# A change to a kernel

A Trainium2 kernel in raw Bass. Each change is traced through the code before it is run; then its result is given, and at the end why.

## The kernel

This version passes the check below. Parts that the changes do not touch are left out, as marked.

~~~python
from contextlib import ExitStack
import concourse.bass as bass
from concourse import mybir
ALU = mybir.AluOpType
ACT = mybir.ActivationFunctionType
AX_X = mybir.AxisListType.X
F32 = mybir.dt.float32
F32R = mybir.dt.float32r
I32 = mybir.dt.int32
U32 = mybir.dt.uint32
BF16 = mybir.dt.bfloat16
EPS = 1e-5
SLOPE = 0.01
def build_program(nc, x_in, ln_params, wq, wk, wv, wo, bo, w1, w2, router_wT, router_b, expert_wT, expert_b, out):
    NBATCH, T, D = x_in.shape
    L = wq.shape[0]
    FF = w1.shape[2]
    E = router_wT.shape[1]
    H = 8
    DH = D // H
    P = 128
    NT = T // P
    HALF = T // 2
    NC = FF // P
    NF = 2 * NC
    assert NBATCH == 4 and D == P and NT == 8 and NC == 4 and E == 8
    with ExitStack() as ctx:
        def sb(name, shape, dt=F32):
            return ctx.enter_context(nc.sbuf_tensor(name, shape, dt))
        def ps(name, shape):
            return ctx.enter_context(nc.psum_tensor(name, shape, F32))
        def sem(name):
            return ctx.enter_context(nc.semaphore(name))
        psT = ps("psT", [P, T])
        psM = ps("psM", [P, T])
        psY = ps("psY", [P, HALF])
        psS = ps("psS", [P, HALF])
        psH = ps("psH", [P, 2, HALF])
        xraw = sb("xraw", [P, NBATCH, T])
        X = sb("X", [P, NBATCH, T])
        gate = sb("gate", [P, NBATCH, T])
        wq_all = sb("wq_all", [P, L, D])
        wk_all = sb("wk_all", [P, L, D])
        wv_all = sb("wv_all", [P, L, D])
        wo_all = sb("wo_all", [P, L, D])
        w1_all = sb("w1_all", [P, L, FF])
        w2_all = sb("w2_all", [P, L, NC, D])
        lnp = sb("lnp", [P, 4, L])
        lns = sb("lns", [P, 4])
        bo_row = sb("bo_row", [1, L, D])
        wk_s = sb("wk_s", [P, D])
        wv_s = sb("wv_s", [P, D])
        w1_hi = sb("w1_hi", [P, NC, P], F32R)
        w1_lo = sb("w1_lo", [P, NC, P], F32R)
        ident = sb("ident", [P, P])
        head_mask = sb("head_mask", [P, P])
        ones = sb("ones", [P, P])
        eighth = sb("eighth", [1, P])
        minus_half = sb("minus_half", [P, NT])
        rank = sb("rank", [P, E])
        st = sb("st", [P, 4, NT, 6])
        sdiff = sb("sdiff", [P, 4, NT])
        sdev = sb("sdev", [P, 4, NT])
        negmean = sb("negmean", [P, 4, NT])
        veps = sb("veps", [P, 4, NT])
        rstd = sb("rstd", [P, 4, NT])
        shift = sb("shift", [P, 4, NT])
        xh1 = sb("xh1", [P, 2, T])
        xnT = sb("xnT", [P, T])
        negkmax = sb("negkmax", [P, 2])
        ksum = sb("ksum", [P, 2])
        krec = sb("krec", [P, 1])
        expk = sb("expk", [P, T])
        expkT = sb("expkT", [P, T])
        qmax = sb("qmax", [P, NT * H])
        qsum = sb("qsum", [P, NT * H])
        qrec = sb("qrec", [P, NT * H])
        qe = sb("qe", [P, T])
        qsm = sb("qsm", [P, T])
        qsmT = sb("qsmT", [P, T])
        gT = sb("gT", [P, D])
        ctxT = sb("ctxT", [P, D])
        mix = sb("mix", [P, D])
        bvm = sb("bvm", [P, D])
        bias_row = sb("bias_row", [P, D])
        xh2 = sb("xh2", [P, T])
        xn2 = sb("xn2", [P, T])
        xn2_hi = sb("xn2_hi", [P, T], F32R)
        xn2_lo = sb("xn2_lo", [P, T], F32R)
        hsl = sb("hsl", [P, 2, HALF])
        hid = sb("hid", [P, NC, HALF])
        last_hi = sb("last_hi", [P, T], F32R)
        last_lo = sb("last_lo", [P, T], F32R)
        rwT = sb("rwT", [P, E])
        rb_bc = sb("rb_bc", [P, E])
        lg = sb("lg", [P, NT, E])
        lmax = sb("lmax", [P, NT])
        eq = sb("eq", [P, NT, E])
        lmax2 = sb("lmax2", [P, NT])
        le = sb("le", [P, NT, E])
        lsum = sb("lsum", [P, NT])
        TT = NBATCH * NT
        SLOTS = TT + E
        GROUP = 4
        NGROUP = SLOTS // GROUP
        LOOPED = (1, 4)
        top_weight = sb("top_weight", [P, TT])
        onehot = sb("onehot", [P, TT, E], BF16)
        earlier = sb("earlier", [P, P], BF16)
        earlier_f = sb("earlier_f", [P, P])
        every = sb("every", [P, P], BF16)
        ones256 = sb("ones256", [P, TT * E])
        tile_row = sb("tile_row", [P, SLOTS], I32)
        tile_row_f = sb("tile_row_f", [P, SLOTS])
        in_tile = sb("in_tile", [P, E, TT])
        running = sb("running", [P, E, TT])
        count = sb("count", [P, E])
        count_neg = sb("count_neg", [P, E], I32)
        pad_int = sb("pad_int", [P, E], I32)
        pad = sb("pad", [P, E])
        pad_run = sb("pad_run", [P, E])
        pad_before = sb("pad_before", [P, E])
        first_row = sb("first_row", [P, E])
        place = sb("place", [P, TT, E])
        row = sb("row", [P, TT])
        row_index = sb("row_index", [P, TT], U32)
        begun = sb("begun", [P, SLOTS, E])
        tile_expert_f = sb("tile_expert_f", [P, SLOTS])
        tile_expert = sb("tile_expert", [P, SLOTS], I32)
        expert_all = sb("expert_all", [P, E, 2 * D])
        zeros = sb("zeros", [P, T])
        xs = sb("xs", [P, GROUP, D])
        xsT = sb("xsT", [P, GROUP * P])
        wb = sb("wb", [P, GROUP, 2 * D])
        ys = sb("ys", [P, GROUP, D])
        sorted_x = nc.dram_tensor("sorted_x", [SLOTS * P, D], F32).ap()
        sorted_y = nc.dram_tensor("sorted_y", [SLOTS * P, D], F32).ap()
        expert_rows = nc.dram_tensor("expert_rows", [E, P, 2 * D], F32).ap()
        WARM_UP = 64
        def expert_tokens(b):
            return hid[:, 2 * (b % 2):2 * (b % 2) + 2, :].rearrange("p c t -> p (c t)")
        def turned_in(l, j):
            if isinstance(l, int):
                return 3 * (l - 1) + j if l >= 1 and j < 3 and 3 * (l - 1) + j < NGROUP else None
            return 3 * l + (j - 3) if j < 3 else None
        def applied_in(l, j):
            return turned_in(l, j - 1) if j >= 1 else None
        S = {}
        def sig(name):
            if name not in S:
                S[name] = sem(name)
            return S[name]
        def wait(eng, name, value):
            if isinstance(value, int) and value <= 0:
                return
            eng.wait_ge(sig(name), value)
        def parts(f):
            if isinstance(f, int) and f == 4 * L - 1:
                return last_hi[:, :], last_lo[:, :]
            return xn2_hi[:, :], xn2_lo[:, :]
        def emptying(n, k):
            return isinstance(n, int) and n == 4 * L + k
        def tile(a, t):
            return a[:, t * P:(t + 1) * P]
        def by_head(a):
            return a.rearrange("p (g d) -> p g d", d=DH)
        def over_head(a):
            return a.unsqueeze(2).broadcast_to([P, NT * H, DH])
        def xb(a, b, lo=0, n=T):
            if isinstance(b, int):
                return a[:, b, lo:lo + n]
            return a[:, :, :].rearrange("p b t -> p (b t)")[:, bass.ds(b * T + lo, n)]
        def of_layer(a, l, lo, n):
            flat = a[:, :, :, :].rearrange("p l c d -> p (l c d)") if len(a.shape) == 4 \
                else a[:, :, :].rearrange("p l d -> p (l d)")
            w = flat.shape[1] // L
            if isinstance(l, int):
                return flat[:, l * w + lo:l * w + lo + n]
            return flat[:, bass.ds(l * w + lo, n)]
        def param(k, l):
            if isinstance(l, int):
                return lnp[:, k, l:l + 1]
            return lnp[:, k, bass.ds(l, 1)]
        def slots(eng, slot):
            for j in range(4):
                slot(0, j)
            with eng.Fori(*LOOPED) as l:
                for j in range(4):
                    slot(l, j)
            for l in range(LOOPED[1], L):
                for j in range(4):
                    slot(l, j)
            for j in range(2):
                slot(L, j)
        def items(l, j):
            def there(lag):
                if isinstance(l, int):
                    n = 4 * l + j - lag
                    return 0 <= n < 4 * L
                return True
            return (there(0), l), (there(1), l if j >= 1 else l - 1), (there(2), l if j >= 2 else l - 1)
        def norm1_next(l, j):
            n = 4 * l + j
            return not isinstance(n, int) or n + 1 < 4 * L
        block = ctx.enter_context(nc.Block())
        @block.sync
        def _(sp):
            sp.dma_start(xraw[:, 0, :], x_in[0].rearrange("(p t) d -> p (t d)", p=P)) \
                .then_inc(sig("x_first_loaded"), 16)
            for b in range(1, NBATCH):
                sp.dma_start(xraw[:, b, :], x_in[b].rearrange("(p t) d -> p (t d)", p=P)) \
                    .then_inc(sig("x_loaded"), 16)
            for l in range(L):
                sp.dma_start(wk_all[:, l, :], wk[l]).then_inc(sig("attn_loaded"), 16)
                sp.dma_start(wq_all[:, l, :], wq[l]).then_inc(sig("attn_loaded"), 16)
                sp.dma_start(wv_all[:, l, :], wv[l]).then_inc(sig("attn_loaded"), 16)
                sp.dma_start(wo_all[:, l, :], wo[l]).then_inc(sig("attn_loaded"), 16)
                sp.dma_start(w1_all[:, l, :], w1[l]).then_inc(sig("ffn_loaded"), 16)
                sp.dma_start(w2_all[:, l, :, :], w2[l].rearrange("(p c) d -> p c d", c=NC)) \
                    .then_inc(sig("ffn_loaded"), 16)
            sp.dma_start(expert_all[:, :, 0:D], expert_wT).then_inc(sig("expert_loaded"), 16)
            sp.dma_start(expert_all[:, :, D:2 * D],
                         expert_b.rearrange("(a e) d -> a e d", a=1).broadcast_to([P, E, D])) \
                .then_inc(sig("expert_loaded"), 16)
            sp.wait_ge(sig("zeros_ready"), 1)
            rows = sorted_x.rearrange("(p r) d -> p (r d)", p=P)
            for k in range(SLOTS // NT):
                sp.dma_start(rows[:, k * T:(k + 1) * T], zeros[:, :]).then_inc(sig("rows_zeroed"), 16)
            sp.wait_ge(sig("expert_loaded"), 32)
            sp.dma_start(expert_rows.rearrange("e p c -> p e c"), expert_all[:, :, :]) \
                .then_inc(sig("sorted_rows_out"), 16)
            def rows_of(a, g):
                a = a.rearrange("(g s p) d -> p g s d", s=GROUP, p=P)
                a = a[:, g:g + 1, :, :] if isinstance(g, int) else a[:, bass.ds(g, 1), :, :]
                return a.rearrange("p g s d -> p (g s) d")
            def slot(l, j):
                g = applied_in(l, j)
                if g is not None:
                    sp.wait_ge(sig("ys_ready"), g + 1)
                    sp.dma_start(rows_of(sorted_y, g), ys[:, :, :]).then_inc(sig("sorted_rows_out"), 16)
                g = turned_in(l, j)
                if g is not None:
                    sp.dma_start(xs[:, :, :], rows_of(sorted_x, g)).then_inc(sig("sorted_loaded"), 16)
                    for k in range(GROUP):
                        at = tile_expert[0:1, g * GROUP + k:g * GROUP + k + 1] if isinstance(g, int)                             else tile_expert[0:1, bass.ds(g * GROUP + k, 1)]
                        e = sp.value_load(at, min_val=0, max_val=E - 1)
                        sp.dma_start(wb[:, k, :], expert_rows[bass.ds(e, 1), :, :].rearrange("a p c -> p (a c)"))                             .then_inc(sig("sorted_loaded"), 16)
            sp.wait_ge(sig("sorted_rows_out"), 16)
            sp.wait_ge(sig("scattered"), 16 * TT)
            sp.wait_ge(sig("tile_expert_ready"), 1)
            slots(sp, slot)
            for b in range(NBATCH - 1):
                sp.wait_ge(sig("out_ready"), b + 1)
                sp.dma_start(out[b].rearrange("(p t) d -> p (t d)", p=P), xraw[:, b, :]) \
                    .then_inc(sig("stored"), 16)
            for half in range(2):
                sp.wait_ge(sig("last_out_ready"), half + 1)
                cols = slice(half * HALF, (half + 1) * HALF)
                sp.dma_start(out[NBATCH - 1].rearrange("(p t) d -> p (t d)", p=P)[:, cols],
                             xraw[:, NBATCH - 1, cols]).then_inc(sig("stored"), 16)
            sp.wait_ge(sig("stored"), 16 * (NBATCH + 1))
        @block.tensor
        def _(pe):
            def transposes(dst, src):
                for t in range(NT):
                    last = nc.tensor.transpose(tile(dst, t), tile(src, t), ident[:, :])
                return last
            def split_product(dst, hi_w, lo_w, hi_x, lo_x):
                nc.tensor.matmul(dst, hi_w, hi_x, start=True, stop=False)
                nc.tensor.matmul(dst, lo_w, hi_x, start=False, stop=False)
                return nc.tensor.matmul(dst, hi_w, lo_x, start=False, stop=True)
            def normalised_tiles(b):
                pe.wait_ge(sig("x0_ready"), b + 1)
                wait(pe, "xn0T_ready", b)
                transposes(psH[:, :, :].rearrange("p a t -> p (a t)"), X[:, b, :]).then_inc(sig("t0_done"), 1)
            def logits(b):
                pe.wait_ge(sig("router_loaded"), 32)
                pe.wait_ge(sig("xn0T_ready"), b + 1)
                wait(pe, "lg_ready", b)
                for t in range(NT):
                    lo = (b * NT + t) * E
                    last = nc.tensor.matmul(psY[:, lo:lo + E], tile(expert_tokens(b), t), rwT[:, :],
                                            start=True, stop=True)
                last.then_inc(sig("logits_done"), 1)
            def ranks():
                pe.wait_ge(sig("onehot_ready"), NBATCH)
                pe.wait_ge(sig("earlier_ready"), 1)
                pe.wait_ge(sig("ones_ready"), 1)
                chosen = onehot[:, :, :].rearrange("p t e -> p (t e)")
                nc.tensor.matmul(psY[:, 0:TT * E], earlier[:, :], chosen, start=True, stop=True)
                nc.tensor.matmul(psY[:, TT * E:2 * TT * E], every[:, :], chosen, start=True, stop=True) \
                    .then_inc(sig("ranks_done"), 1)
            def route_step(n, i):
                if n == 0 and i in (1, 3, 6):
                    normalised_tiles((1, 3, 6).index(i))
                if n == 0 and i in (2, 4, 7):
                    logits((2, 4, 7).index(i))
                if n == 1 and i == 0:
                    normalised_tiles(3)
                if n == 1 and i == 1:
                    logits(3)
                if n == 1 and i == 6:
                    ranks()
            def turn_rows(g):
                pe.wait_ge(sig("sorted_loaded"), 16 * (GROUP + 1) * (g + 1))
                for k in range(GROUP):
                    last = nc.tensor.transpose(psS[:, k * P:(k + 1) * P], xs[:, k, :], ident[:, :])
                last.then_inc(sig("xs_turned"), 1)
            def apply_expert(g):
                pe.wait_ge(sig("xsT_ready"), g + 1)
                for k in range(GROUP):
                    last = nc.tensor.matmul(psS[:, k * P:(k + 1) * P], tile(xsT, k), wb[:, k, 0:D], start=True, stop=True)
                last.then_inc(sig("ys_done"), 1)
# ... lines 314 to 316 left out
            def w1_step(f, i):
                half, c = i // NC, i % NC
                if isinstance(f, int) and f == 0 and i < 2:
                    pe.wait_ge(sig("xn0T_ready"), NBATCH)
                if c == 0:
                    pe.wait_ge(sig("xn2_lo_ready"), 2 * f + half + 1)
                wait(pe, "hid_ready", NF * f + i - 1)
                cols = slice(half * HALF, (half + 1) * HALF)
                hi, lo = parts(f)
                split_product(psH[:, i % 2, :], w1_hi[:, c, :], w1_lo[:, c, :], hi[:, cols], lo[:, cols]) \
                    .then_inc(sig("h_done"), 1)
            def w2_step(f, l, i):
                c = i % NC
                pe.wait_ge(sig("hid_ready"), NF * f + i + 1)
                if isinstance(f, int) and f == 0 and i == 0:
                    pe.wait_ge(sig("row_ready"), 1)
                if c == 0:
                    wait(pe, "y_added", 2 * f + i // NC)
                for t in range(4):
                    last = nc.tensor.matmul(tile(psY, t), tile(hid[:, i % NC, :], t), of_layer(w2_all, l, c * D, D),
                                            start=(c == 0 and t == 0), stop=(c == NC - 1), skip_group_check=True)
                if c == NC - 1:
                    last.then_inc(sig("y_done"), 1)
            def norm2_transposes(n, attn):
                if attn:
                    wait(pe, "xh2_ready", NT * n)
                    pe.wait_ge(sig("qsmT_ready"), n + 1)
                else:
                    pe.wait_ge(sig("xh2_ready"), NT * (n - 1) + 4)
                    pe.wait_ge(sig("xh2b_ready"), 1)
                transposes(psT, xh2).then_inc(sig("t2_done"), 1)
            def slot(l, j):
                (attn, _), (norm2, _), (ffn, lf) = items(l, j)
                n = 4 * l + j
                f = n - 2
                def ffn_step(i):
                    if ffn:
# ... lines 354 to 357 left out
                        if i >= 2:
                            w2_step(f, lf, i - 2)
                    elif attn:
                        route_step(n, i)
                    if i == 2 and applied_in(l, j) is not None:
                        apply_expert(applied_in(l, j))
                    if i == 8 and turned_in(l, j) is not None:
                        turn_rows(turned_in(l, j))
                ffn_step(0)
# ... lines 367 to 395 left out
                if attn:
                    pe.wait_ge(sig("expkT_ready"), n + 1)
                    wait(pe, "mix_ready", n)
                    if applied_in(l, j) is not None:
                        pe.wait_ge(sig("ys_ready"), applied_in(l, j) + 1)
                    pe.wait_ge(sig("bias_ready"), l + 1)
# ... lines 402 to 443 left out
            transposes(psT, xh1[:, 0, :]).then_inc(sig("t1_done"), 1)
            slots(pe, slot)
        @block.scalar
        def _(act):
# ... lines 448 to 452 left out
            def normalise_input(b):
                act.wait_ge(sig("in_shift"), b + 1)
                for t in range(NT):
                    last = nc.scalar.activation(xb(X, b, t * P, P), xb(xraw, b, t * P, P), ACT.Identity,
                                                bias=shift[:, 2 + b % 2, t:t + 1], scale=rstd[:, 2 + b % 2, t:t + 1])
                last.then_inc(sig("x0_ready"), 1)
            def feature_major(b):
                act.wait_ge(sig("t0_done"), b + 1)
                wait(act, "logits_done", b - 1)
                nc.scalar.activation(expert_tokens(b), psH[:, :, :].rearrange("p a t -> p (a t)"), ACT.Copy) \
                    .then_inc(sig("xn0T_ready"), 1)
            def router_exponentials(b):
                act.wait_ge(sig("lsub_ready"), b + 1)
                nc.scalar.activation(le[:, :, :], lg[:, :, :], ACT.Exp).then_inc(sig("lexp_ready"), 1)
# ... lines 467 to 479 left out
            def rows_by_feature(g):
                act.wait_ge(sig("xs_turned"), g + 1)
                nc.scalar.activation(xsT[:, :], psS[:, :], ACT.Copy).then_inc(sig("xsT_ready"), 1)
# ... lines 483 to 485 left out
            for k in range(4):
                nc.scalar.activation(tile(xh1[:, 0, :], k), xb(X, 0, k * P, P), ACT.Identity,
                                     bias=shift[:, 0, k:k + 1], scale=rstd[:, 0, k:k + 1]) \
                    .then_inc(sig("xh1a_ready"), 1)
            def silu(b):
                act.wait_ge(sig("weighted"), b + 1)
                nc.scalar.activation(gate[:, b, :], gate[:, b, :], ACT.Silu).then_inc(sig("gate_ready"), 1)
            def slot(l, j):
                (attn, _), (norm2, _), (ffn, _) = items(l, j)
                n = 4 * l + j
                f = n - 2
                def slope(i):
                    if ffn:
                        act.wait_ge(sig("h_done"), NF * f + i + 1)
                        nc.scalar.activation(hsl[:, i % 2, :], psH[:, i % 2, :], ACT.Copy, scale=SLOPE) \
                            .then_inc(sig("hsl_ready"), 1)
                    elif attn:
                        route_step(n, i)
                def normalise(norm, tiles):
                    if not (norm2, norm1_next(l, j))[norm == 0]:
                        return
                    if tiles.start == 0 and norm == 0:
                        act.wait_ge(sig("ln1_shift"), n + 2)
                        wait(act, "g_done", n)
                    elif tiles.start == 0:
                        wait(act, "ln2_shift", n)
                        wait(act, "t2_done", n - 1)
                    dst = xh1[:, (j + 1) % 2, :] if norm == 0 else xh2
                    batch = (j + 1) % 4 if norm == 0 else (j - 1) % 4
                    for t in tiles:
                        nc.scalar.activation(tile(dst, t), xb(X, batch, t * P, P), ACT.Identity,
                                             bias=shift[:, norm, t:t + 1], scale=rstd[:, norm, t:t + 1]) \
                            .then_inc(sig(("xh1a_ready", "xh2_ready")[norm]), 1)
                def feature_major_norm2():
                    act.wait_ge(sig("t2_done"), n)
                    wait(act, "xn2_lo_ready", 2 * (n - 1))
                    if j == 1:
                        act.wait_ge(sig("ln2_staged"), l + 1)
                    nc.scalar.activation(xn2[:, :], psT[:, :], ACT.Identity, bias=lns[:, 3:4], scale=lns[:, 2:3]) \
                        .then_inc(sig("xn2_ready"), 1)
# ... lines 526 to 544 left out
                if emptying(n, 0):
                    silu(0)
                else:
                    normalise(1, range(0, 2))
                if attn:
# ... lines 550 to 555 left out
                slope(4)
                normalise(1, range(0, 4) if emptying(n, 0) else range(2, 8 if ffn else 5))
                slope(5)
                if not ffn:
# ... lines 560 to 569 left out
                if norm2 and attn:
                    feature_major_norm2()
                if turned_in(l, j) is not None:
                    rows_by_feature(turned_in(l, j))
            slots(act, slot)
        @block.vector
        def _(dve):
            def tile_statistics(norm, name, src, tiles=range(NT)):
                for t in tiles:
                    last = nc.vector.bn_stats(st[:, norm, t, :], src(t))
                last.then_inc(sig(name + "_st"), 1)
            def token_statistics(norm, name, st_count, count):
# ... lines 582 to 587 left out
                nc.vector.tensor_tensor(sdiff[:, norm, :], sdiff[:, norm, :], sdiff[:, norm, :], ALU.mult)
                nc.vector.tensor_scalar(negmean[:, norm, :], negmean[:, norm, :], -0.5, None, ALU.mult)
                nc.vector.tensor_scalar(sdev[:, norm, :], sdev[:, norm, :], 1.0 / D, EPS, ALU.mult, ALU.add) \
                    .then_inc(sig(name + "_sq"), 1)
# ... lines 592 to 594 left out
            def input_statistics(b, half):
                tile_statistics(2 + b % 2, "in", lambda t: xb(xraw, b, t * P, P), range(4 * half, 4 * half + 4))
            def input_variances(b):
                wait(dve, "x0_ready", b - 1)
                token_statistics(2 + b % 2, "in", 2 * b + 2, b + 1)
# ... lines 600 to 624 left out
            def top_weights(b):
                dve.wait_ge(sig("lexp_ready"), b + 1)
                nc.vector.tensor_reduce(lsum[:, :], le[:, :, :], AX_X, ALU.add).then_inc(sig("lsum_ready"), 1)
                dve.wait_ge(sig("lsum_ready"), b + 1)
                nc.vector.reciprocal(top_weight[:, b * NT:(b + 1) * NT], lsum[:, :]).then_inc(sig("top_weight_ready"), 1)
            def places():
                def after(step):
                    dve.wait_ge(sig("place_step"), step)
                def whole(a):
                    return a[:, :, :].rearrange("p a b -> p (a b)")
                last_of = running[:, :, TT - 1]
                dve.wait_ge(sig("ranks_done"), 1)
                dve.wait_ge(sig("ones_ready"), 1)
                nc.vector.tensor_copy(in_tile[:, :, :],
                                      psY[:, TT * E:2 * TT * E].rearrange("p (t e) -> p e t", e=E)) \
                    .then_inc(sig("place_step"), 1)
                after(1)
                nc.vector.tensor_tensor_scan(whole(running), ones256[:, :], whole(in_tile), 0.0, ALU.mult, ALU.add) \
                    .then_inc(sig("place_step"), 1)
                after(2)
                nc.vector.tensor_copy(count[:, 0:1], running[:, 0, TT - 1:TT])
                nc.vector.tensor_tensor(count[:, 1:E], running[:, 1:E, TT - 1], running[:, 0:E - 1, TT - 1],
                                        ALU.subtract).then_inc(sig("place_step"), 1)
                after(3)
                nc.vector.tensor_scalar(count_neg[:, :], count[:, :], -1.0, None, ALU.mult) \
                    .then_inc(sig("place_step"), 1)
                nc.vector.tensor_tensor(first_row[:, :], last_of, count[:, :], ALU.subtract) \
                    .then_inc(sig("place_step"), 1)
                after(5)
                nc.vector.tensor_scalar(pad_int[:, :], count_neg[:, :], P - 1, None, ALU.bitwise_and) \
                    .then_inc(sig("place_step"), 1)
                after(6)
# ... lines 657 to 666 left out
                nc.vector.tensor_tensor(running[:, :, :], running[:, :, :],
                                        pad_before[:, :].unsqueeze(2).broadcast_to([P, E, TT]), ALU.add) \
                    .then_inc(sig("place_step"), 1)
                nc.vector.tensor_tensor(first_row[:, :], first_row[:, :], pad_before[:, :], ALU.add) \
                    .then_inc(sig("place_step"), 1)
                after(12)
                nc.vector.tensor_tensor(place[:, :, :], running[:, :, :].rearrange("p e t -> p t e"),
                                        psY[:, 0:TT * E].rearrange("p (t e) -> p t e", e=E), ALU.add) \
                    .then_inc(sig("place_step"), 1)
                dve.wait_ge(sig("tile_row_ready"), 1)
# ... lines 677 to 688 left out
                nc.vector.tensor_copy(row_index[:, :], row[:, :]).then_inc(sig("row_ready"), 1)
                nc.vector.tensor_scalar(tile_expert[:, :], tile_expert_f[:, :], -1.0, None, ALU.add) \
                    .then_inc(sig("tile_expert_ready"), 1)
            def route_step(n, i):
                if n == 0 and i in (2, 4, 6):
                    route((2, 4, 6).index(i))
                if n == 0 and i in (3, 5, 7):
                    top_weights((3, 5, 7).index(i))
                if n == 1 and i == 1:
                    route(3)
                if n == 1 and i == 2:
                    top_weights(3)
                if n == 1 and i == 6:
                    places()
            def expert_bias(g):
                dve.wait_ge(sig("ys_done"), g + 1)
                dve.wait_ge(sig("sorted_rows_out"), 16 * (g + 1))
                nc.vector.tensor_tensor(ys[:, :, :], psS[:, :].rearrange("p (k d) -> p k d", d=D), wb[:, :, D:2 * D],
                                        ALU.add).then_inc(sig("ys_ready"), 1)
            def normalise_rest(item, batch, par):
                dve.wait_ge(sig("ln1_shift"), item + 1)
                wait(dve, "g_done", item - 1)
                for t in range(4, 8):
                    last = nc.vector.tensor_scalar(tile(xh1[:, par, :], t), xb(X, batch, t * P, P),
                                                   rstd[:, 0, t:t + 1], shift[:, 0, t:t + 1], ALU.mult, ALU.add)
                last.then_inc(sig("xh1b_ready"), 1)
            def norm1_half(batch, half):
                tile_statistics(0, "ln1", lambda t: xb(X, batch, t * P, P), range(4 * half, 4 * half + 4))
            dve.wait_ge(sig("x_first_loaded"), 16)
            input_statistics(0, 0)
# ... lines 719 to 746 left out
            def stage_w1(l):
                wait(dve, "h_done", NF * (4 * l))
                nc.vector.tensor_copy(w1_hi[:, :, :],
                                      of_layer(w1_all, l, 0, FF).rearrange("p (m c) -> p c m", c=NC)) \
                    .then_inc(sig("w1_hi_ready"), 1)
            def add_y(f, batch, half):
                dve.wait_ge(sig("y_done"), 2 * f + half + 1)
                nc.vector.tensor_tensor(xb(X, batch, half * HALF, HALF), xb(X, batch, half * HALF, HALF), psY[:, :],
                                        ALU.add).then_inc(sig("y_added"), 1)
            def gated(b, half=None):
                cols = slice(0, T) if half is None else slice(half * HALF, (half + 1) * HALF)
                dve.wait_ge(sig("gate_ready"), b + 1)
                dve.wait_ge(sig("y_added"), 2 * (4 * L - NBATCH + b) + (2 if half is None else half + 1))
                nc.vector.tensor_tensor(gate[:, b, cols], gate[:, b, cols], X[:, b, cols], ALU.mult) \
                    .then_inc(sig("gated"), 1)
                if half is not None:
                    dve.wait_ge(sig("gated"), NBATCH + half)
                    nc.vector.tensor_tensor(xraw[:, b, cols], xraw[:, b, cols], gate[:, b, cols], ALU.add) \
                        .then_inc(sig("last_out_ready"), 1)
            def slot(l, j):
                (attn, _), (norm2, _), (ffn, lf) = items(l, j)
                n = 4 * l + j
# ... lines 769 to 772 left out
                def leaky(i):
                    if ffn:
                        dve.wait_ge(sig("hsl_ready"), NF * f + i + 1)
                        nc.vector.tensor_tensor(hid[:, i % NC, :], psH[:, i % 2, :], hsl[:, i % 2, :], ALU.max) \
                            .then_inc(sig("hid_ready"), 1)
                    elif attn:
                        route_step(n, i)
                def high_part(f):
                    dve.wait_ge(sig("xn2_ready"), f + 1)
                    nc.vector.tensor_copy(parts(f)[0], xn2[:, :]).then_inc(sig("xn2_hi_ready"), 1)
# ... lines 783 to 799 left out
                if norm2:
                    if isinstance(n, int) and n < NBATCH:
                        dve.wait_ge(sig("t0_done"), n)
                        dve.wait_ge(sig("xn_kept"), n + 1)
                    dve.wait_ge(sig("attn_done"), n)
                    nc.vector.tensor_tensor(xb(X, nbatch), xb(X, nbatch), psM[:, :], ALU.add) \
                        .then_inc(sig("x1_added"), 1)
                last_ffn = 4 * l + j - 3
                if not isinstance(last_ffn, int) or last_ffn >= 0:
                    add_y(last_ffn, (j - 3) % 4, 1)
                if emptying(n, 0):
                    leaky(0)
                if norm2:
                    dve.wait_ge(sig("x1_added"), n)
                    tile_statistics(1, "ln2", lambda t: xb(X, nbatch, t * P, P))
                if ffn and not emptying(n, 1):
                    leaky(1 if emptying(n, 0) else 0)
                if norm2:
                    wait(dve, "ln2_shift", n - 1)
# ... lines 819 to 831 left out
                leaky(2)
                if applied_in(l, j) is not None:
                    expert_bias(applied_in(l, j))
                if emptying(n, 1):
# ... lines 836 to 850 left out
                if norm1_next(l, j):
                    if isinstance(n, int) and n + 1 < NBATCH:
                        dve.wait_ge(sig("x0_ready"), n + 2)
                    wait(dve, "y_added", 2 * (n - 3) + 2)
# ... lines 855 to 857 left out
                if emptying(n, 0):
                    dve.wait_ge(sig("ln2_shift"), n)
                    wait(dve, "t2_done", n - 1)
                    for t in range(4, 8):
                        last = nc.vector.tensor_scalar(tile(xh2, t), xb(X, nbatch, t * P, P),
                                                       rstd[:, 1, t:t + 1], shift[:, 1, t:t + 1], ALU.mult, ALU.add)
                    last.then_inc(sig("xh2b_ready"), 1)
# ... lines 865 to 872 left out
                if attn:
# ... lines 874 to 876 left out
                    dve.wait_ge(sig("g_done"), n + 1)
                    nc.vector.tensor_scalar(gT[:, :], psS[:, 0:D], lns[:, 0:1], None, ALU.mult) \
                        .then_inc(sig("gT_ready"), 1)
                if emptying(n, 0):
                    gated(0)
                if ffn:
                    add_y(f, fbatch, 0)
                if emptying(n, 1):
                    gated(2)
                if not ffn:
                    leaky(5)
                if attn:
                    dve.wait_ge(sig("ctx_done"), n + 1)
                    nc.vector.tensor_tensor(ctxT[:, :], psS[:, 0:D], head_mask[:, :], ALU.mult) \
                        .then_inc(sig("ctx_ready"), 1)
                if ffn:
                    leaky(5)
                if emptying(n, 0):
                    high_part(n - 1)
                leaky(6)
                if attn:
                    dve.wait_ge(sig("mix_done"), n + 1)
                    dve.wait_ge(sig("krec_ready"), n + 1)
                    nc.vector.scalar_tensor_tensor(mix[:, :], psS[:, 0:D], krec[:, 0:1], bias_row[:, :],
                                                   ALU.mult, ALU.add).then_inc(sig("mix_ready"), 1)
                if norm1_next(l, j):
                    normalise_rest(n + 1, (j + 1) % 4, (j + 1) % 2)
                leaky(7)
                if not isinstance(n, int) or n + 2 < 4 * L:
                    if isinstance(n, int) and n + 2 < NBATCH:
                        dve.wait_ge(sig("x0_ready"), n + 3)
                    wait(dve, "y_added", 2 * (n - 2) + 1)
                    norm1_half((j + 2) % 4, 0)
                if emptying(n, 1):
                    gated(NBATCH - 1, 0)
                if attn and j == (0 if isinstance(n, int) and n < 4 else 1):
                    stage_w1(l)
            dve.wait_ge(sig("param_loaded"), 16 * 2)
            dve.wait_ge(sig("attn_loaded"), 16 * 4 * L)
            dve.wait_ge(sig("ffn_loaded"), 16 * 2 * L)
            norm1_half(1, 0)
            slots(dve, slot)
            add_y(4 * L - 1, 3, 1)
            gated(NBATCH - 1, 1)
        @block.gpsimd
        def _(pool):
            nc.gpsimd.memset(ident[:, :], 0.0).then_inc(sig("const_ready"), 1)
            nc.gpsimd.memset(head_mask[:, :], 1.0).then_inc(sig("const_ready"), 1)
            nc.gpsimd.memset(minus_half[:, :], -0.5).then_inc(sig("const_ready"), 1)
            nc.gpsimd.memset(zeros[:, :], 0.0).then_inc(sig("zeros_ready"), 1)
            nc.gpsimd.memset(earlier_f[:, :], 1.0).then_inc(sig("earlier_f_ready"), 1)
            pool.wait_ge(sig("const_ready"), 3)
            nc.gpsimd.affine_select(out=ident[:, :], in_=ident[:, :], compare_op=ALU.not_equal, fill=1.0, base=0,
                                    pattern=[[-1, P]], channel_multiplier=1).then_inc(sig("const_ready"), 1)
            by = head_mask[:, :].rearrange("p (g d) -> p g d", d=DH)
            nc.gpsimd.affine_select(out=by, in_=by, compare_op=ALU.is_ge, fill=0.0, base=0,
                                    pattern=[[-DH, H], [0, DH]], channel_multiplier=1) \
                .then_inc(sig("mask_step"), 1)
            pool.wait_ge(sig("mask_step"), 1)
            nc.gpsimd.affine_select(out=by, in_=by, compare_op=ALU.is_ge, fill=0.0, base=DH - 1,
                                    pattern=[[DH, H], [0, DH]], channel_multiplier=-1) \
                .then_inc(sig("mask_ready"), 1)
            for e in range(E):
                nc.gpsimd.memset(rank[:, e:e + 1], float(E - e)).then_inc(sig("rank_ready"), 1)
            pool.wait_ge(sig("earlier_f_ready"), 1)
            nc.gpsimd.affine_select(out=earlier_f[:, :], in_=earlier_f[:, :], compare_op=ALU.is_ge, fill=0.0, base=-1,
                                    pattern=[[1, P]], channel_multiplier=-1).then_inc(sig("earlier_f_ready"), 1)
            nc.gpsimd.iota(tile_row[:, :], pattern=[[P, SLOTS]], base=0, channel_multiplier=0) \
                .then_inc(sig("tile_row_ready"), 1)
            def reciprocal_deviations(norm, name, count):
                pool.wait_ge(sig(name + "_var"), count)
                nc.gpsimd.tensor_tensor(rstd[:, norm, :], veps[:, norm, :], minus_half[:, :], ALU.pow) \
                    .then_inc(sig(name + "_rstd"), 1)
                pool.wait_ge(sig(name + "_rstd"), count)
                nc.gpsimd.tensor_tensor(shift[:, norm, :], negmean[:, norm, :], rstd[:, norm, :], ALU.mult) \
                    .then_inc(sig(name + "_shift"), 1)
            def keep_normalised(b):
                pool.wait_ge(sig("x0_ready"), b + 1)
                nc.gpsimd.tensor_copy(gate[:, b, :], X[:, b, :]).then_inc(sig("xn_kept"), 1)
            def scatter(tiles):
                pool.wait_ge(sig("row_ready"), 1)
                pool.wait_ge(sig("xn_kept"), NBATCH)
                pool.wait_ge(sig("rows_zeroed"), 16 * (SLOTS // NT))
                for u in tiles:
                    nc.gpsimd.indirect_dma_start(sorted_x, bass.IndirectOffsetOnAxis(row_index[:, u:u + 1], 0),
                                                 xb(gate, u // NT, (u % NT) * P, P), None) \
                        .then_inc(sig("scattered"), 16)
            def gather(b):
                pool.wait_ge(sig("sorted_rows_out"), 16 * (NGROUP + 1))
                for t in range(NT):
                    u = b * NT + t
                    nc.gpsimd.indirect_dma_start(xb(gate, b, t * P, P), None, sorted_y,
                                                 bass.IndirectOffsetOnAxis(row_index[:, u:u + 1], 0)) \
                        .then_inc(sig("gathered"), 16)
            def weigh(b):
                pool.wait_ge(sig("gathered"), 16 * NT * (b + 1))
                pool.wait_ge(sig("top_weight_ready"), NBATCH)
                by_tile = gate[:, b, :].rearrange("p (t d) -> p t d", d=D)
                nc.gpsimd.tensor_tensor(by_tile, by_tile,
                                        top_weight[:, b * NT:(b + 1) * NT].unsqueeze(2).broadcast_to([P, NT, D]),
                                        ALU.mult).then_inc(sig("weighted"), 1)
            def split_w1(l):
                pool.wait_ge(sig("w1_hi_ready"), l + 1)
                nc.gpsimd.tensor_tensor(w1_lo[:, :, :],
                                        of_layer(w1_all, l, 0, FF).rearrange("p (m c) -> p c m", c=NC),
                                        w1_hi[:, :, :].bitcast(F32), ALU.subtract).then_inc(sig("w1_staged"), 1)
            def slot(l, j):
                (attn, _), (norm2, _), (ffn, _) = items(l, j)
                n = 4 * l + j
                f = n - 2
                def low_part(f):
                    pool.wait_ge(sig("xn2_hi_ready"), f + 1)
                    hi, lo = parts(f)
                    for h in range(2):
                        cols = slice(h * HALF, (h + 1) * HALF)
                        nc.gpsimd.tensor_tensor(lo[:, cols], xn2[:, cols], hi[:, cols].bitcast(F32),
                                                ALU.subtract).then_inc(sig("xn2_lo_ready"), 1)
                if ffn and not emptying(n, 1):
                    low_part(f)
                if norm2:
                    wait(pool, "xh2_ready", NT * (n - 1))
                    reciprocal_deviations(1, "ln2", n)
                if emptying(n, 0):
                    low_part(n - 1)
                if norm1_next(l, j):
                    pool.wait_ge(sig("xh1a_ready"), 4 * (n + 1))
                    pool.wait_ge(sig("xh1b_ready"), n + 1)
                    reciprocal_deviations(0, "ln1", n + 2)
                if attn:
                    pool.wait_ge(sig("qrec_ready"), n + 1)
                    wait(pool, "tq_done", n)
                    nc.gpsimd.tensor_tensor(by_head(qsm[:, :]), by_head(qe[:, :]), over_head(qrec[:, :]), ALU.mult) \
                        .then_inc(sig("qsm_ready"), 1)
                if isinstance(n, int) and n == 0:
                    keep_normalised(2)
                    keep_normalised(3)
                if isinstance(n, int) and 1 <= n <= 3:
                    scatter((range(0, 8), range(8, 20), range(20, TT))[n - 1])
                if attn and isinstance(l, int) and l == L - 1:
                    if j > 0:
                        weigh(j - 1)
                    gather(j)
                if emptying(n, 0):
                    weigh(NBATCH - 1)
                if attn and j == (0 if isinstance(n, int) and n < 4 else 1):
                    split_w1(l)
            reciprocal_deviations(2, "in", 1)
            reciprocal_deviations(3, "in", 2)
            reciprocal_deviations(0, "ln1", 1)
            reciprocal_deviations(2, "in", 3)
            keep_normalised(0)
            keep_normalised(1)
            reciprocal_deviations(3, "in", 4)
            slots(pool, slot)
            for b in range(NBATCH - 1):
                pool.wait_ge(sig("gated"), b + 1)
                nc.gpsimd.tensor_tensor(xraw[:, b, :], xraw[:, b, :], gate[:, b, :], ALU.add) \
                    .then_inc(sig("out_ready"), 1)
_OUTS = [((4, 1024, 128), 'float32')]
def kernel(**inputs):
    import numpy as _np
    import concourse.bacc as _bacc
    from concourse import mybir as _mybir
    from concourse.bass_utils import run_bass_kernel_spmd as _run
    a = {k[3:]: _np.asarray(v) for k, v in inputs.items()}
    laid_out = {
        "x": a["attn_x"],
        "ln_params": _np.stack([a[f"attn_{k}"].T for k in ("ln1_w", "ln1_b", "ln2_w", "ln2_b")], axis=1),
        "wq": a["attn_wq"], "wk": a["attn_wk"], "wv": a["attn_wv"], "wo": a["attn_wo"], "bo": a["attn_bo"],
        "w1": a["attn_w1"], "w2": a["attn_w2"],
        "router_wT": a["ffn_router_w"].T, "router_b": a["ffn_router_b"],
        "expert_wT": a["ffn_expert_w"].transpose(2, 0, 1), "expert_b": a["ffn_expert_b"],
    }
    nc = _bacc.Bacc("TRN2", target_bir_lowering=False, num_devices=1)
    arrays, args = {}, []
    for name, value in laid_out.items():
        value = _np.ascontiguousarray(value)
        arrays[f"in_{name}_dram"] = value
        args.append(nc.dram_tensor(f"in_{name}_dram", value.shape, _mybir.dt.from_np(value.dtype),
                                   kind="ExternalInput").ap())
    for i, (shape, dtype) in enumerate(_OUTS):
        dt = _mybir.dt.from_np(_np.dtype(dtype))
        args.append(nc.dram_tensor(f"out_{i}_dram", shape, dt, kind="ExternalOutput").ap())
    build_program(nc, *args)
    r = _run(nc, [arrays], core_ids=[0])
    return r.results[0]["out_0_dram"]
~~~

## The check

Each version is built for the chip and then run in the instruction-level simulator with its race detector on. The run must end, and the outputs must be finite and agree with the reference within bounds. A version can fail by a data race, a semaphore race, a deadlock, NaN or inf, wrong values, a read of memory that it has not written, or a refusal by the build. The simulator fills memory that was never written with NaN and refuses most reads of bytes that still belong to an earlier tile.

## Change 1, to the kernel above

~~~diff
--- before.py
+++ after.py
@@ -103,7 +103,7 @@
         SLOTS = TT + E
         GROUP = 4
         NGROUP = SLOTS // GROUP
-        LOOPED = (1, 4)
+        LOOPED = (2, 4)
         top_weight = sb("top_weight", [P, TT])
         onehot = sb("onehot", [P, TT, E], BF16)
         earlier = sb("earlier", [P, P], BF16)
@@ -141,8 +141,9 @@
             return hid[:, 2 * (b % 2):2 * (b % 2) + 2, :].rearrange("p c t -> p (c t)")
         def turned_in(l, j):
             if isinstance(l, int):
-                return 3 * (l - 1) + j if l >= 1 and j < 3 and 3 * (l - 1) + j < NGROUP else None
-            return 3 * l + (j - 3) if j < 3 else None
+                g = 3 * (l - 2) + j + 1
+                return g if 0 <= g < NGROUP and j < 3 and 4 * l + j >= 6 else None
+            return 3 * l + (j - 5) if j < 3 else None
         def applied_in(l, j):
             return turned_in(l, j - 1) if j >= 1 else None
         S = {}
@@ -184,6 +185,8 @@
         def slots(eng, slot):
             for j in range(4):
                 slot(0, j)
+            for j in range(4):
+                slot(1, j)
             with eng.Fori(*LOOPED) as l:
                 for j in range(4):
                     slot(l, j)
@@ -961,11 +964,10 @@
                     nc.gpsimd.indirect_dma_start(sorted_x, bass.IndirectOffsetOnAxis(row_index[:, u:u + 1], 0),
                                                  xb(gate, u // NT, (u % NT) * P, P), None) \
                         .then_inc(sig("scattered"), 16)
-            def gather(b):
+            def gather(tiles):
                 pool.wait_ge(sig("sorted_rows_out"), 16 * (NGROUP + 1))
-                for t in range(NT):
-                    u = b * NT + t
-                    nc.gpsimd.indirect_dma_start(xb(gate, b, t * P, P), None, sorted_y,
+                for u in tiles:
+                    nc.gpsimd.indirect_dma_start(xb(gate, u // NT, (u % NT) * P, P), None, sorted_y,
                                                  bass.IndirectOffsetOnAxis(row_index[:, u:u + 1], 0)) \
                         .then_inc(sig("gathered"), 16)
             def weigh(b):
@@ -991,11 +993,21 @@
                         cols = slice(h * HALF, (h + 1) * HALF)
                         nc.gpsimd.tensor_tensor(lo[:, cols], xn2[:, cols], hi[:, cols].bitcast(F32),
                                                 ALU.subtract).then_inc(sig("xn2_lo_ready"), 1)
+                def move_rows(first, end):
+                    if isinstance(n, int) and 1 <= n <= 4:
+                        if n > 1:
+                            scatter(range(NT * (n - 1) + first, NT * (n - 1) + end))
+                        elif first == 6:
+                            scatter(range(0, NT))
+                    if isinstance(n, int) and 4 * L - 4 <= n < 4 * L:
+                        gather(range(NT * j + first, NT * j + end))
                 if ffn and not emptying(n, 1):
                     low_part(f)
+                move_rows(0, 2)
                 if norm2:
                     wait(pool, "xh2_ready", NT * (n - 1))
                     reciprocal_deviations(1, "ln2", n)
+                move_rows(2, 6)
                 if emptying(n, 0):
                     low_part(n - 1)
                 if norm1_next(l, j):
@@ -1010,12 +1022,9 @@
                 if isinstance(n, int) and n == 0:
                     keep_normalised(2)
                     keep_normalised(3)
-                if isinstance(n, int) and 1 <= n <= 3:
-                    scatter((range(0, 8), range(8, 20), range(20, TT))[n - 1])
-                if attn and isinstance(l, int) and l == L - 1:
-                    if j > 0:
-                        weigh(j - 1)
-                    gather(j)
+                move_rows(6, 8)
+                if attn and isinstance(n, int) and n > 4 * L - 4:
+                    weigh(j - 1)
                 if emptying(n, 0):
                     weigh(NBATCH - 1)
                 if attn and j == (0 if isinstance(n, int) and n < 4 else 1):
~~~

### Trace

1. The hunks in order.
 - `LOOPED` becomes (2, 4): the runtime loop covers l = 2, 3.
 - `turned_in` is renumbered, and `applied_in` follows it. This touches `xs`, `wb`, `ys`, `psS`, `sorted_loaded`, `xs_turned`, `ys_ready` and `sorted_rows_out`.
 - `slots` now emits slot(1, 0..3) statically before the loop.
 - `gather` takes a range of tiles and writes `gate` by indirect DMA, with +16 on `gathered` per tile.
 - `move_rows(first, end)` is added and called with (0, 2), (2, 6) and (6, 8) in the Pool slot. It touches `sorted_x`, `gate`, `row_index`, `scattered` and `gathered`.
 - The old scatter/weigh/gather block goes. `weigh(j - 1)` now stands after `move_rows(6, 8)`.

2. Group numbering. Static: g = 3(l-2)+j+1 = 3l+j-5. Looped: `3 * l + (j - 5)`, the same value.
 - l=1: j=0 gives -2, j=1 gives -1, j=2 gives 0, so only group 0, at n=6.
 - l=2 gives 1, 2, 3. l=3 gives 4, 5, 6. l=4 gives 7, 8, 9. l=5 starts at 10, which is refused by `g < NGROUP` (SLOTS = 40, NGROUP = 10).
 - Every group 0..9 appears once. `applied_in` gives group 0 at (1,3), group 3 at (2,3) and group 9 at (4,3), n=19.
 - The `4 * l + j >= 6` term removes nothing more. The numbering is complete.

3. Peeling of l=1. With n in 4..7 as an integer, which tests change? `n < NBATCH`, `n + 1 < NBATCH` and `n + 2 < NBATCH` are false. `f == 0` needs n=2. `items` yields all true. `stage_w1` and `split_w1` take j==1, as the symbolic branch does. The route steps need n of 0 or 1. In the printed lines the static slots otherwise match the loop body, apart from `move_rows` at n=4 (step 4) and the groups of step 2. Parts of `slot` and `ffn_step` are left out and are not guessed.

4. Scatter coverage. n=1: only `first == 6` fires, `scatter(range(0, NT))`, tiles 0..7. n=2: 8-9, 10-13, 14-15. n=3: 16..23. n=4: 24..31. That is 32 DMAs, `scattered` = 512, and SP waits `16 * TT` = 512, the exact total. Each call waits for `row_ready`, `xn_kept` >= 4 (posted by Pool at n=0 or before) and the full `rows_zeroed` of 80. `gate` is next written by `gather`, behind `sorted_rows_out`, which SP raises to 176 only after its full `scattered` wait. Ordered.

5. Does SP's later start starve anyone? Group 0 is wanted by PE at slot 6 in `turn_rows(0)`. The last scatter is issued by Pool in slot 4, and no printed scatter wait depends on SP's group loads. SP then loads `xs` and four `wb` blocks, 80 on `sorted_loaded`. The next load follows SP's `ys_ready` wait, so PE's `16 * (GROUP + 1) * (g + 1)` always sees an exact total: 80, 160, ..., 800. No cycle.

6. The value of L. Gather needs `sorted_rows_out` >= 16*11 = 176, so group 9 must be through DVE. In the passing code group 9 is applied at n=17. With L=5 the old `gather(0)` would block Pool at slot 16, while DVE slot 17 first needs leaky(0) with f=15, which needs `xn2_lo_ready` from Pool slot 17: a cycle. The passing code therefore has L >= 6. Now group 9 is applied at n=19, and the first gather is at the start of Pool slot 4L-4 >= 20. DVE slot 19 needs `low_part(17)`, issued in Pool slot 19, already past. The wait can be met even with L=6.

7. Gather coverage. Slot n = 4L-4+j calls `range(NT * j + first, NT * j + end)`. j=0: tiles 0-1, 2-5, 6-7. j=3: 24-25, 26-29, 30-31. The total is 32 tiles and 512 on `gathered`. The destination `xb(gate, u // NT, (u % NT) * P, P)` names each tile of `gate` once. No bounds problem.

8. Does `weigh` still wait for exactly its own batch? Its line is `pool.wait_ge(sig("gathered"), 16 * NT * (b + 1))`.
 - Before: at slot 4L-3, `weigh(0)` came first, then `gather(1)`. When the wait for 128 ran, exactly 8 DMAs had been issued, able to give 128 at most, so 128 meant that all of batch 0 had landed.
 - Now at slot 4L-3: `move_rows(0, 2)` issues tiles 8, 9; `move_rows(2, 6)` issues 10..13; `move_rows(6, 8)` issues 14, 15; only then does `weigh(0)` wait for 128. Sixteen DMAs have been issued by then, with up to 256 increments.
 - Slot 4L-2: `weigh(1)` waits for 256 with 384 issued. Slot 4L-1: `weigh(2)` waits for 384 with 512 issued. Slot 4L: `weigh(3)` waits for 512 with 512 issued, exact.

9. Could something else prove that batch 0 landed? The waits between gather(0) and weigh(0) on Pool are for `sorted_rows_out` (already 176), `xh2_ready`, `ln2_var`, `ln2_rstd`, `xn2_hi_ready`, `xh1a_ready`, `xh1b_ready`, `ln1_var`, `ln1_rstd`, `qrec_ready` and `tq_done`. None concerns the gather DMAs, and no other printed line waits on `gathered`. Does the Pool queue's order help? The Trainium skill (DMA: Bandwidth & Descriptors) says that 16 engines finish independently, that completion is not FIFO per issuer, and that two DMAs in flight sharing one semaphore can let a wait pass before the earlier one has landed. For example, 15 increments from tile 7 plus one from tile 8 give 128 with a share of tile 7 absent. This stays open.

10. Consequence. `weigh(0)` reads and overwrites `gate[:, 0, :]` while a gather DMA may still write it. The root is the wait at 128, which increments of batch 1 can meet. Elsewhere the printed DMA waits ask for the full issued total, and the first x load has its own `x_first_loaded`.

11. Remaining places. `silu(b)` waits `weighted` >= b+1, from Pool, in order. `weigh(2)` and `weigh(3)` increment `weighted` in turn. Operand kinds and engines are unchanged, and no storage is added.

12. Weighing. Numbering, peeling, scatter and the L bound close. The shared `gathered` semaphore does not: three waits each have eight later DMAs outstanding. The data race on `gate` follows from the ambiguous wait, so the semaphore race is expected to be named first. The remaining doubt is whether the checker treats indirect DMAs on one queue as ordered.

Verdict before the run: it fails with a semaphore race (chance of passing: 12 in 100).

### Result

The version failed with a semaphore race.

~~~text
SemaphoreRace: Pool (I-8202) waits for semaphore $213 gathered >= 128, which can be met by Pool (I-8119) (incremented it to 16), Pool (I-8122) (incremented it to 32), Pool (I-8131) (incremented it to 48), Pool (I-8134) (incremented it to 64), Pool (I-8137) (incremented it to 80), Pool (I-8140) (incremented it to 96), Pool (I-8153) (incremented it to 112), Pool (I-8156) (incremented it to 128) and also by Pool (I-8163) (incremented it to 144), Pool (I-8166) (incremented it to 160), Pool (I-8175) (incremented it to 176), Pool (I-8178) (incremented it to 192), Pool (I-8181) (incremented it to 208), Pool (I-8184) (incremented it to 224), Pool (I-8197) (incremented it to 240), Pool (I-8200) (incremented it to 256): on hardware the wait may pass after either.
~~~

## Trying a fix

Steps 8 to 10 found this fault: the wait for `gathered` >= 128 is `weigh(0)`. I-8119 to I-8156 (16 to 128) are batch 0's gathers; I-8163 to I-8200 (144 to 256) are batch 1's, now issued before that wait.

~~~diff
--- before.py
+++ after.py
@@ -970,7 +970,7 @@
                     nc.gpsimd.indirect_dma_start(xb(gate, u // NT, (u % NT) * P, P), None, sorted_y,
                                                  bass.IndirectOffsetOnAxis(row_index[:, u:u + 1], 0)) \
-                        .then_inc(sig("gathered"), 16)
+                        .then_inc(sig(("gathered", "gathered_odd")[u // NT % 2]), 16)
             def weigh(b):
-                pool.wait_ge(sig("gathered"), 16 * NT * (b + 1))
+                pool.wait_ge(sig(("gathered", "gathered_odd")[b % 2]), 16 * NT * (b // 2 + 1))
                 pool.wait_ge(sig("top_weight_ready"), NBATCH)
                 by_tile = gate[:, b, :].rearrange("p (t d) -> p t d", d=D)
~~~

Even and odd batches count apart, to 128 and then 256. Batch 2's gathers follow `weigh(0)` on Pool and batch 3's follow `weigh(1)`, so no uncounted increment precedes its semaphore's wait. This also closes the same slip at `weigh(1)` and `weigh(2)`. One semaphore is added; its budget and any fault in the left-out lines that the race hid are the remaining risks. Chance of passing: 88 in 100.

The patched version passed the check.

The pass confirms that no wait in the program is ambiguous to the checker any more; the patched version was not run on a chip. The patch cures the fault: each wait in `weigh` now equals everything issued so far on its own semaphore. It keeps the early issue of the gathers, at the price of one more semaphore. No other printed place needs mending. No run tested `weigh(1)` or `weigh(2)` alone.

## Why change 1 failed

A wait for a total proves that a batch has landed only if every increment beyond that total is ordered after the wait, or after all the increments that the total counts. Here batch 1's gathers were issued before the wait, with nothing that ordered them after the end of batch 0's. The DMA page of the Trainium skill gives the ground: the engines of a DMA post their increments independently, so those of a later DMA can fill the count. Before the change, `weigh(j - 1)` stood before `gather(j)`, and this protected the lines. By that page a chip can be harmed: `weigh(0)` could multiply stale parts of `gate`, or a late gather write could replace weighted values (not run).

The trace in hindsight. The forecast was right, and by the true cause. Step 8 decided it with its count of DMAs issued before each wait, and step 9 found no other proof that batch 0 had landed. The doubt in step 12, whether indirect DMAs on one queue count as ordered, is settled for this wait: the checker does not take their increments of `gathered` as ordered. The pass of the patched version agrees with steps 2 to 7 for this checker, on numbering, scatter coverage and the absence of a deadlock. Step 3 left the omitted parts of `slot` and `ffn_step` open. Step 6 inferred L >= 6 from the passing code, since L is not printed.

To carry over. When a change issues DMAs earlier, recount for each wait on their shared semaphore how many increments can be in flight. A cumulative threshold that equals everything issued so far on that semaphore proves the earlier batch, if every later increment is ordered after the wait or after the ones that the threshold counts. If more has been issued, the extra increments must be ordered after the ones that the threshold counts.
